# A change to a kernel

A Trainium2 kernel in raw Bass. Each change is traced through the code before it is run; then its result is given, and at the end why.

## The inputs

From the reference program:

~~~python
kernel_name = 'mk_audio_tower_d1_tok_audfeat512_r4_f85d8a'
~~~

The reference program's inputs, by name, type and shape:

~~~text
x: float32 [8, 375, 128]
L0_tok_W_z: float32 [128, 128, 2]
L0_tok_b_z: float32 [128]
L0_tok_W_f: float32 [128, 128, 2]
L0_tok_b_f: float32 [128]
L0_tok_W_o: float32 [128, 128, 2]
L0_tok_b_o: float32 [128]
L0_attn_pos_emb: float32 [511, 128]
L0_attn_ln_w: float32 [128]
L0_attn_ln_b: float32 [128]
L0_attn_Wq: float32 [128, 128]
L0_attn_bq: float32 [128]
L0_attn_Wk: float32 [128, 128]
L0_attn_bk: float32 [128]
L0_attn_Wv: float32 [128, 128]
L0_attn_bv: float32 [128]
L0_attn_Wo: float32 [128, 128]
L0_attn_bo: float32 [128]
L0_attn_Wp: float32 [128, 128]
L0_attn_pos_bias_u: float32 [128]
L0_attn_pos_bias_v: float32 [128]
L0_ffn_gate_w: float32 [128, 16]
L0_ffn_routing_bias: float32 [16]
L0_ffn_w1: float32 [16, 128, 1365]
L0_ffn_w2: float32 [16, 128, 1365]
L0_ffn_w3: float32 [16, 1365, 128]
L0_ffn_sw1: float32 [128, 1365]
L0_ffn_sw2: float32 [128, 1365]
L0_ffn_sw3: float32 [1365, 128]
~~~

## The kernel

This version passes the check below. Parts that the changes do not touch are left out, as marked.

~~~python
from contextlib import ExitStack
import numpy as np
import concourse.bass as bass
from concourse import mybir
F32 = mybir.dt.float32
F32R = mybir.dt.float32r
I32 = mybir.dt.int32
U32 = mybir.dt.uint32
ALU = mybir.AluOpType
ACT = mybir.ActivationFunctionType
AX = mybir.AxisListType
P = 128
B = 8
T_IN = 375
T = T_IN - 1
NT = 3
TP = NT * P
T_LAST = T - (NT - 1) * P
X_LAST = T_IN - (NT - 1) * P
D = 128
NH = 8
HD = D // NH
NPAIR = NH // 2
# ... lines 24 to 26 left out
TOPK = 4
# ... lines 28 to 31 left out
UNITS = NH * NT
NTILES = B * NT
GT = 2 * P
ROUTED = (B * T * TOPK + E * (GT - 1)) // GT
ROUTED += ROUTED % 2
SHARED = NTILES * P // GT
REGION = -(-(B * T + GT) // GT) * GT
# ... lines 39 to 41 left out
class Steps:
    def __init__(self, engine, sem, alone=None):
        self.engine, self.sem, self.alone, self.base, self.n = engine, sem, alone, 0, 0
# ... lines 45 to 52 left out
    def leave(self, turns, per_turn):
        assert self.n == per_turn, (self.n, per_turn)
        self.base, self.n = self.outer + turns * per_turn, 0
def wait(engine, sem, value, alone=None):
    if not (isinstance(value, int) and value <= 0):
        engine.wait_ge(sem, value)
        if alone is not None and not isinstance(value, int):
            engine.sem_inc(alone, 1)
POS_AT = {s: [s - 4] for s in range(4, 20)}
POS_AT.update({s: [2 * s - 24, 2 * s - 23] for s in range(20, 24)})
def side_jobs(prev, nxt):
# ... lines 64 to 82 stand in the diff
        def sb(name, shape, dt=F32):
            return ctx.enter_context(nc.sbuf_tensor(name, shape, dt))
        def sem(name):
            return ctx.enter_context(nc.semaphore(name))
        bank = [ctx.enter_context(nc.psum_tensor(f"bank{i}", [P, 512], F32)) for i in range(8)]
        pos_dram = nc.dram_tensor("pos_scores", (NH, TP * POSW), F32).ap()
        xg_dram = nc.dram_tensor("dispatched_x", (XG_ROWS, D), F32).ap()
        xs_dram = nc.dram_tensor("shared_x", (NTILES * P, D), F32).ap()
        yg_dram = nc.dram_tensor("routed_y", (ROUTED * GT, D), F32).ap()
        ys_dram = nc.dram_tensor("shared_y", (NTILES * P, D), F32).ap()
# ... lines 93 to 95 left out
        head_rows = sb("head_rows", [NH, D])
        template = sb("template", [P, 4, P])
        spread_q_hi = sb("spread_q_hi", [P, NPAIR, P], F32R)
        spread_q_lo = sb("spread_q_lo", [P, NPAIR, P], F32R)
        spread_k_hi = sb("spread_k_hi", [P, NPAIR, P], F32R)
        spread_k_lo = sb("spread_k_lo", [P, NPAIR, P], F32R)
# ... lines 102 to 107 left out
        zeros = sb("zeros", [P, 2, D])
# ... lines 109 to 122 left out
        cols = sb("cols", [P, 9])
        qbias = sb("qbias", [P, 2])
        bv_row = sb("bv_row", [P, D])
# ... lines 126 to 128 left out
        hnT = sb("hnT", [P, B * TP])
# ... lines 130 to 145 left out
        hnb = sb("hnb", [P, TP])
        t_qu = sb("t_qu", [P, TP])
        t_qv = sb("t_qv", [P, TP])
        t_k = sb("t_k", [P, 512])
        hi_qu, lo_qu = sb("hi_qu", [P, TP], F32R), sb("lo_qu", [P, TP], F32R)
        hi_qv, lo_qv = sb("hi_qv", [P, TP], F32R), sb("lo_qv", [P, TP], F32R)
        hi_k, lo_k = sb("hi_k", [P, 512], F32R), sb("lo_k", [P, 512], F32R)
        qu_stack = sb("qu_stack", [P, NPAIR, TP], F32R)
        qv_stack = sb("qv_stack", [P, NPAIR, TP], F32R)
        k_stack = sb("k_stack", [P, NPAIR, TP], F32R)
# ... lines 156 to 164 left out
        probsT = sb("probsT", [P, 2, NT, TP])
# ... lines 166 to 172 left out
        top_v = sb("top_v", [P, NT, 8])
        top_i = sb("top_i", [P, NT, 8], U32)
        top_f = sb("top_f", [P, NT, TOPK])
# ... lines 176 to 178 left out
        before = sb("before", [P, NT + 1, E])
        place = sb("place", [P, NT, E])
        slot_f = sb("slot_f", [P, NT * TOPK])
        slot_i = sb("slot_i", [P, NT * TOPK], I32)
        all_slot = sb("all_slot", [P, NTILES, TOPK])
        all_expert = sb("all_expert", [P, NTILES, TOPK])
        all_top = sb("all_top", [P, NTILES, TOPK])
# ... lines 186 to 207 left out
        w3s = [view(flatten, [P, FC, D]),
               view(pos_out[:, :, :, :].rearrange("p a b c -> p (a b c)"), [P, FC, D])]
# ... lines 210 to 216 left out
        room2 = probsT[:, :, :, :].rearrange("p a b c -> p (a b c)")
        gathered = hnT[:, 0:2 * NT * TOPK * D].rearrange("p (s t d) -> p s t d", s=2, t=NT * TOPK)
# ... lines 219 to 227 left out
        conv_ps, conv_sb = sem("conv_ps"), sem("conv_sb")
        hT_ready, h_ps = sem("hT_ready"), sem("h_ps")
        var_ready, rstd_ready = sem("var_ready"), sem("rstd_ready")
        n2_ready, n2_ps, hn_ready = sem("n2_ready"), sem("n2_ps"), sem("hn_ready")
        hx_ready, hx_done = sem("hx_ready"), sem("hx_done")
# ... lines 233 to 239 stand in the diff
        content_ps, scored, probs_ready = sem("content_ps"), sem("scored"), sem("probs_ready")
        probsT_ps, probsT_sb, av_done = sem("probsT_ps"), sem("probsT_sb"), sem("av_done")
        inv_ready, oT_copied = sem("inv_ready"), sem("oT_copied")
        h2_ready, x2_ready, h2_kept = sem("h2_ready"), sem("x2_ready"), sem("h2_kept")
        x2_stored, chosen_ready = sem("x2_stored"), sem("chosen_ready")
# ... lines 245 to 257 left out
        def shifted(h, t):
            base = pos_dram[h:h + 1, 0:TP * POSW]
            return bass.AP(base.tensor, base.offset + T + t * P * NPOS, [[NPOS, P], [1, T]])
# ... lines 261 to 263 left out
        def _(sp):
# ... lines 265 to 270 left out
            for i, n in enumerate(["tok_b_z", "tok_b_f", "tok_b_o", "attn_bq", "attn_bk", "attn_pos_bias_u",
                                   "attn_pos_bias_v", "attn_ln_w", "attn_ln_b"]):
                sp.dma_start(cols[:, i:i + 1], a[n].rearrange("(p o) -> p o", o=1)).then_inc(weights_in, 16)
            for dst, n in ((bv_row, "attn_bv"), (bo_row, "attn_bo"), (rb_row, "ffn_routing_bias")):
                src = a[n].rearrange("(o n) -> o n", o=1)
                sp.dma_start(dst[:, :], src.to_broadcast([P, src.shape[1]])).then_inc(weights_in, 16)
            sp.dma_start(gate_w[:, :], a["ffn_gate_w"]).then_inc(weights_in, 16)
            def load_x(b):
# ... lines 279 to 281 left out
                sp.dma_start(x_in[0:X_LAST, NT - 1, :], a["x"][bass.ds(b, 1), (NT - 1) * P:T_IN, :].rearrange(
                    "o p d -> (o p) d")).then_inc(x_loaded, 16)
            load_x(0)
            with sp.Fori(1, B) as b:
                load_x(b)
            def write_pos(b, h):
                wait(sp, pos_sb, UNITS * b + NT * h + NT, sp_gate)
                wait(sp, pos_read[h % 4], 16 * NT * (2 * b - 1 + h // 4))
                sp.dma_start(pos_rows[:, h, :].rearrange("(t p) w -> p t w", p=P), pos_out[:, h % 2, :, :]).then_inc(
                    pos_written[h % 2], 16)
            def read_pos(b, h):
                wait(sp, scored, UNITS * b + NT * (h - 3))
                wait(sp, pos_written[h % 2], 16 * (4 * b + h // 2 + 1))
                for t in range(NT):
                    sp.dma_start(pos_in[:, h % 4, t, :], shifted(h, t)).then_inc(pos_read[h % 4], 16)
            def sp_body(b, att, prev, nxt):
                order = []
                if nxt:
                    done = {m: s for s, ms in POS_AT.items() for m in ms}
                    order += [(done[NT * h + NT - 1] + 0.5, write_pos, b + 1, h) for h in range(NH)]
                if att:
                    order += [(NT * h + 2.2, read_pos, b, h + 4) for h in range(4)]
                if nxt:
                    order += [(NT * h + 2.2 if att else 23.6 + h, read_pos, b + 1, h - 4) for h in range(4, NH)]
                if prev:
                    order += [(12.1, None, b, 0)]
                for _, what, bb, h in sorted(order, key=lambda o: o[0]):
                    if what is not None:
                        what(bb, h)
                        continue
                    wait(sp, x2_ready, bb)
                    sp.dma_start(xs_dram[bass.ds((bb - 1) * TP, TP), :].rearrange("(t p) d -> p t d", p=P),
# ... lines 314 to 321 stand in the diff
            sp.wait_ge(scattered, 16 * B * NT * TOPK)
            for e in range(E):
                row = sp.value_load(pad_row[0:1, e:e + 1], min_val=0, max_val=ZERO_ROW - GT)
                sp.dma_start(xg_dram[bass.ds(row, GT), :].rearrange("(t p) d -> p t d", p=P), zeros[:, :, :]).then_inc(pads_written, 16)
            sp.dma_start(xg_dram[ZERO_ROW:ZERO_ROW + GT, :].rearrange("(t p) d -> p t d", p=P), zeros[:, :, :]).then_inc(pads_written, 16)
# ... lines 327 to 332 left out
            def load_routed(j, s):
                wait(sp, y_ps, j - 1, sp_gate)
                wait(sp, xe_ps, j - 1, sp_gate)
                e = sp.value_load(table[0:1, 0, bass.ds(j, 1)], min_val=0, max_val=E - 1)
                row = sp.value_load(table[0:1, 1, bass.ds(j, 1)], min_val=0, max_val=ZERO_ROW)
                sp.dma_start(xe[:, s, :, :], xg_dram[bass.ds(row, GT), :].rearrange("(t p) d -> p t d", p=P)).then_inc(xe_loaded[s], 16)
                load_weights(s, a["ffn_w1"][bass.ds(e, 1), :, :].rearrange("o d f -> (o d) f"),
                             a["ffn_w2"][bass.ds(e, 1), :, :].rearrange("o d f -> (o d) f"),
                             a["ffn_w3"][bass.ds(e, 1), 0:(FC - 1) * P, :].rearrange("o (c p) d -> p (o c) d", p=P),
                             a["ffn_w3"][bass.ds(e, 1), (FC - 1) * P:F, :].rearrange("o p d -> (o p) d"))
            def store_y(j, s, dram, row):
                sp.wait_ge(y_rows_ready, j + 1)
                sp.dma_start(dram[bass.ds(row, GT), :].rearrange("(t p) d -> p t d", p=P), y_rows[:, s, :, :]).then_inc(y_stored[s], 16)
            load_routed(0, 0)
            load_routed(1, 1)
            with sp.Fori(0, ROUTED // 2 - 1) as i:
# ... lines 349 to 351 left out
            def load_shared(j, s):
                wait(sp, xe_ps, ROUTED + j - 1)
                sp.dma_start(xe[:, s, :, :], xs_dram[bass.ds(j * GT, GT), :].rearrange("(t p) d -> p t d", p=P)).then_inc(xe_loaded[s], 16)
# ... lines 355 to 369 left out
            def load_shared_rows(b, s):
                wait(sp, combined, b - 1)
                sp.dma_start(shared_in[:, s, :].rearrange("p (t d) -> p t d", t=NT),
                             ys_dram[bass.ds(b * TP, TP), :].rearrange("(t p) d -> p t d", p=P)).then_inc(shared_loaded[s], 16)
            def store_out(b):
                sp.wait_ge(combined, b + 1)
                rows = out[bass.ds(b, 1), :, :]
                sp.dma_start(rows[:, 0:(NT - 1) * P, :].rearrange("o (t p) d -> p (o t) d", p=P),
                             total[:, bass.ds(b, 1), 0:(NT - 1) * D].rearrange("p o (t d) -> p (o t) d", d=D)).then_inc(out_stored, 16)
                sp.dma_start(rows[:, (NT - 1) * P:T, :].rearrange("o p d -> (o p) d"),
                             total[0:T_LAST, bass.ds(b, 1), (NT - 1) * D:TP].rearrange("p o d -> p (o d)")).then_inc(out_stored, 16)
# ... lines 381 to 390 left out
        def _(pool):
            g = nc.gpsimd
            step = Steps(pool, pool_step, pool_gate)
            def pw(sem_, value):
                wait(pool, sem_, value, pool_gate)
# ... lines 396 to 411 left out
            step.did(g.affine_select(out=head_rows[:], in_=head_rows[:], compare_op=ALU.is_ge, fill=0.0, base=HD - 1,
                                     pattern=[[-1, D]], channel_multiplier=HD))
            for n, spread in enumerate((spread_q_hi, spread_q_lo, spread_k_hi, spread_k_lo)):
                for j in range(NPAIR):
# ... lines 416 to 424 left out
            step.did(g.memset(hT[:, T:TP], 0.0))
            step.did(g.memset(probs[:, :, T:TP], 0.0))
# ... lines 427 to 429 left out
            step.did(g.affine_select(out=valid[:], in_=ones[:, 0:NT * TOPK], compare_op=ALU.is_gt, fill=0.0, base=T,
                                     pattern=[[-P, NT], [0, TOPK]], channel_multiplier=-1))
            step.did(g.affine_select(out=dump_rows[:], in_=dump_rows[:], compare_op=ALU.is_ge, fill=0.0, base=-T,
# ... lines 433 to 435 left out
            def inverse_root(n):
                pw(var_ready, n + 1)
                step.did(g.tensor_scalar_add(vareps[:], mv[:, :, 1], EPS))
                step.settle()
                g.tensor_tensor(rstd[:], vareps[:], minus_half[:], ALU.pow).then_inc(rstd_ready, 1)
            def pool_mixer(b):
                inverse_root(2 * b)
                inverse_root(2 * b + 1)
                pw(hx_ready, b + 1)
# ... lines 445 to 458 stand in the diff
                pool_mixer(b)
# ... lines 460 to 506 stand in the diff
                pw(y_stored[s], 16 * ROUTED // 2)
            pw(weights_ready, 1)
            def gather(b, s):
                pw(combined, b - 1)
                for t in range(NT):
                    for k in range(TOPK):
                        c = t * TOPK + k
                        step.did(g.tensor_copy(slot_i[:, c:c + 1], y_index[:, bass.ds(b * NT + t, 1), k]))
                        step.settle()
                        pool.indirect_dma_start(gathered[:, s, c, :], None, yg_dram[:, :],
                                                bass.IndirectOffsetOnAxis(slot_i[:, c:c + 1], 0)).then_inc(gather_done[s], 16)
            gather(0, 0)
            pw(gather_done[0], 16 * NT * TOPK)
            gather(1, 1)
            PER = 2 * NT * TOPK
            with pool.Fori(1, B // 2) as i:
                step.enter(i - 1, PER)
                for s in range(2):
                    pw(gather_done[1 - s], 16 * NT * TOPK * (i + s))
                    gather(2 * i + s, s)
            step.leave(B // 2 - 1, PER)
        @block.tensor
        def _(pe):
            mm, tr = nc.tensor.matmul, nc.tensor.transpose
# ... lines 531 to 543 left out
            mm(bank[4][:, :], wT[:, 10, :], posT[:, :], start=True, stop=True).then_inc(setup_ps, 1)
            pe.wait_ge(split_ready, 1)
            for j in range(NPAIR):
                wait(pe, setup_sb, 5 + j)
                mm(bank[5][:, :], spread_k_hi[:, j, :], hi_k[:, :], start=True, stop=False)
                mm(bank[5][:, :], spread_k_lo[:, j, :], lo_k[:, :], start=False, stop=True).then_inc(setup_ps, 1)
            def pe_mixer(b):
# ... lines 551 to 556 left out
                for i in range(3):
                    mm(bank[1 + i][:, 0:T], wT[:, 2 * i, :], xT[:, 0:T], start=True, stop=False)
                    mm(bank[1 + i][:, 0:T], wT[:, 2 * i + 1, :], xT[:, 1:T_IN], start=False, stop=True).then_inc(conv_ps, 1)
# ... lines 560 to 570 left out
            pe.wait_ge(hn_ready, B)
            mi = bank[7]
            def side(b, pos_in_list, name, j):
                index = jobs_before(b) + pos_in_list
                wait(pe, misc_free, index)
                if name == "q":
                    pe.wait_ge(hnb_ready, b + 2)
# ... lines 578 to 580 left out
                elif name == "v":
                    for t in range(NT):
                        ins = mm(mi[:, t * P:(t + 1) * P], hnb[:, t * P:(t + 1) * P], wT[:, 8, :], start=True, stop=True)
                elif name in ("sqv", "squ", "sk"):
                    hi, lo, sh, sl = {"sqv": (hi_qv, lo_qv, spread_q_hi, spread_q_lo),
                                      "squ": (hi_qu, lo_qu, spread_q_hi, spread_q_lo),
                                      "sk": (hi_k, lo_k, spread_k_hi, spread_k_lo)}[name]
                    if j == 0:
                        pe.wait_ge(split_ready, 3 * b + {"sqv": 5, "squ": 6, "sk": 7}[name])
                    mm(mi[:, 0:TP], sh[:, j, :], hi[:, 0:TP], start=True, stop=False)
                    ins = mm(mi[:, 0:TP], sl[:, j, :], lo[:, 0:TP], start=False, stop=True)
                elif name == "rt":
                    pe.wait_ge(inv_ready, b)
                    for t in range(NT):
                        ins = tr(mi[0:NH, t * P:(t + 1) * P], inv_rowsum[:].rearrange("p (h t) -> p t h", t=NT)[:, t, :], ident[:])
                elif name == "rb":
                    ins = mm(mi[:, 0:TP], head_rows[:, :], inv_T[:, :], start=True, stop=True)
                elif name == "wo":
                    for t in range(NT):
                        ins = mm(mi[:, t * P:(t + 1) * P], oT[:, t * P:(t + 1) * P], wT[:, 9, :], start=True, stop=True)
                elif name == "x2t":
                    pe.wait_ge(x2_ready, b)
                    for t in range(NT):
                        ins = tr(mi[:, t * P:(t + 1) * P], x2[:, t, :], ident[:])
                elif name == "gate":
                    for t in range(NT):
                        ins = mm(mi[:, t * E:(t + 1) * E], x2T[:, t * P:(t + 1) * P], gate_w[:, :], start=True, stop=True)
                elif name == "count":
                    pe.wait_ge(chosen_ready, b)
                    flat = chosen[:, :, :].rearrange("p t e -> p (t e)")
                    mm(mi[:, 0:NT * E], tri[:, :], flat, start=True, stop=True)
                    ins = mm(mi[:, NT * E:2 * NT * E], ones[:, :], flat, start=True, stop=True)
                ins.then_inc(misc_ps, 1)
# ... lines 614 to 630 stand in the diff
                            pair, half = h1 // 2, 64 * (h1 % 2)
                            if m % (2 * NT) == 0:
                                pe.wait_ge(misc_free, jobs_before(b) + where["sqv", pair] + 1)
# ... lines 634 to 649 stand in the diff
                            wait(pe, oT_copied, b)
                        for c in range(NT):
                            rows = P if c < NT - 1 else T_LAST
                            ins = mm(bank[6][:, 0:TP], v_diag[0:rows, c, hh, :], probsT[0:rows, hh % 2, c, :],
                                     start=hh == 0 and c == 0, stop=hh == NH - 1 and c == NT - 1)
# ... lines 655 to 662 stand in the diff
            def chunks(c):
                return [k for k in (2 * c, 2 * c + 1) if k < FC]
            def width(k):
                return P if k < FC - 1 else F_LAST
            def transposes(j, s, n):
                pe.wait_ge(xe_loaded[s], 16 * n)
# ... lines 669 to 678 left out
            def tile(j, s, ws, n, w_count, after, before_this):
# ... lines 680 to 683 left out
                def down(c):
                    pe.wait_ge(gated_ready, PAIRS * j + c + 1)
                    for i, k in enumerate(chunks(c)):
                        ins = mm(bank[4 + s][:, 0:GT], w3s[ws][0:width(k), k, :], gated[0:width(k), c % 2, i * GT:(i + 1) * GT],
# ... lines 688 to 718 left out
        def _(act):
# ... lines 720 to 722 left out
            for n in range(3):
                act.wait_ge(pe_ready, n + 1)
                w = 4 if n < 2 else 3
                nc.scalar.copy(wT[:, 4 * n:4 * n + w, :].rearrange("p a b -> p (a b)"), bank[n][:, 0:w * P]).then_inc(setup_sb, 1)
            act.wait_ge(pe_ready, 4)
            act.wait_ge(consts_ready, 1)
            nc.scalar.copy(posT[:, 0:NPOS], bank[3][:, 0:NPOS]).then_inc(setup_sb, 1)
            act.wait_ge(weights_in, 16 * N_SMALL)
            step.did(nc.scalar.mul(qbias[:, :], cols[:, 5:7], -0.25))
            step.did(nc.scalar.mul(fz[:, 0:1], cols[:, 3:4], -0.25))
            step.settle()
            f(qbias[:, :], qbias[:, :], ACT.Identity, bias=fz[:, 0:1]).then_inc(setup_sb, 1)
            act.wait_ge(pe_ready, 5)
            nc.scalar.copy(t_k[:, :], bank[4][:, :]).then_inc(t_ready, 1)
            for j in range(NPAIR):
                act.wait_ge(pe_ready, 6 + j)
                nc.scalar.copy(p_stack[:, j, :], bank[5][:, :]).then_inc(setup_sb, 1)
            def act_mixer(b):
                act.wait_ge(xT_ps, b + 1)
                nc.scalar.copy(xT[:, 0:T_IN], bank[0][:, 0:T_IN]).then_inc(xT_sb, 1)
                for i, fn in enumerate((ACT.Tanh, ACT.Sigmoid, ACT.Sigmoid)):
# ... lines 744 to 746 left out
                    f(gates[:, i, :], bank[1 + i][:, 0:T], fn, bias=cols[:, i:i + 1]).then_inc(conv_sb, 1)
                act.wait_ge(n2_ps, b + 1)
                f(hnT[:, bass.ds(b * TP, TP)], bank[5][:, 0:TP], ACT.Identity, bias=cols[:, 8:9],
                  scale=cols[:, 7:8]).then_inc(hn_ready, 1)
            act_mixer(0)
            with act.Fori(1, B) as b:
                act_mixer(b)
            mi = bank[7]
            def act_side(b, i, name, j):
                n = jobs_before(b) + i
                if name == "q":
# ... lines 758 to 771 stand in the diff
                    nc.scalar.copy(dst[:, j, :], mi[:, 0:TP]).then_inc(misc_free, 1)
# ... lines 773 to 779 stand in the diff
                    u = UNITS * b + s
                    if att and s < UNITS:
                        act.wait_ge(scored, u + 1)
                        wait(act, probsT_ps, u - 1)
                        if s == 0:
                            wait(act, inv_ready, b)
# ... lines 786 to 809 stand in the diff
            f(all_top[:, :, :], all_top[:, :, :], ACT.Exp).then_inc(top_exp, 1)
            PAIRS = (FC + 1) // 2
            def act_tile(j, s):
                for c in range(PAIRS):
                    full = 2 * c + 1 < FC
# ... lines 815 to 823 left out
                nc.scalar.copy(yT[:, s, :], bank[4 + s][:, 0:GT]).then_inc(y_sb, 1)
            act_tile(0, 0)
            act_tile(1, 1)
            with act.Fori(1, (ROUTED + SHARED) // 2) as i:
# ... lines 828 to 830 left out
        def _(dve):
# ... lines 832 to 841 left out
            def normalise(dst, srcs, n, sem_):
                dve.wait_ge(rstd_ready, n + 1)
                for t, src in enumerate(srcs):
                    ins = v.tensor_scalar(dst[:, t, :], src, mv[:, t, 0:1], rstd[:, t:t + 1], ALU.subtract, ALU.mult)
                    if sem_ is None:
                        step.did(ins)
                if sem_ is not None:
                    ins.then_inc(sem_, 1)
            def dve_mixer(b):
# ... lines 851 to 857 left out
                v.tensor_tensor(hT[:, 0:T], cell[:, :], gates[:, 2, :], ALU.mult).then_inc(hT_ready, 1)
# ... lines 859 to 866 left out
                v.tensor_tensor(hx_part[:, :], bank[4][:, 0:TP], x1[:, :, :].rearrange("p t d -> p (t d)"), ALU.add).then_inc(hx_ready, 1)
# ... lines 868 to 871 left out
            PER = 2 + 3 + 3 + 3
            with dve.Fori(0, B) as b:
                step.enter(b, PER)
                dve_mixer(b)
            step.leave(B, PER)
            mi = bank[7]
            def dve_side(b, i, name):
                n = jobs_before(b) + i
                if name not in ("v", "rt", "rb", "wo", "gate", "count"):
                    return
                dve.wait_ge(misc_ps, n + 1)
# ... lines 883 to 891 stand in the diff
                    dve.wait_ge(oT_copied, b)
                    v.tensor_tensor(oT[:, :], oT_raw[:, :], mi[:, 0:TP], ALU.mult).then_inc(misc_free, 1)
                elif name == "wo":
                    wait(dve, h2_kept, 4 * (b - 1))
                    wait(dve, x2_stored, 16 * (b - 1))
                    wait(dve, scattered, 16 * NT * TOPK * (b - 1))
                    v.tensor_tensor(h2[:, :, :].rearrange("p t d -> p (t d)"), mi[:, 0:TP],
                                    HX[:, bass.ds(b - 1, 1), :].rearrange("p o d -> p (o d)"), ALU.add).then_inc(misc_free, 1)
                    dve.wait_ge(misc_free, n + 1)
# ... lines 901 to 903 left out
                elif name == "gate":
                    v.tensor_tensor(logits[:, :, :], mi[:, 0:NT * E].rearrange("p (t e) -> p t e", t=NT),
                                    rb_row[:, :].unsqueeze(1).to_broadcast([P, NT, E]), ALU.add).then_inc(misc_free, 1)
                    wait(dve, misc_free, n + 1, dve_gate)
                    for t in range(NT):
                        step.did(v.max(top_v[:, t, :], logits[:, t, :]))
                    step.settle(dve_gate)
                    for t in range(NT):
                        step.did(v.max_index(top_i[:, t, :], top_v[:, t, :], logits[:, t, :]))
                    step.settle()
                    step.did(v.tensor_copy(top_f[:, :, :], top_i[:, :, 0:TOPK]))
                    step.settle()
                    flat = top_f[:, :, :].rearrange("p t k -> p (t k)")
                    step.did(v.tensor_tensor(onehot[:, :, :], flat.unsqueeze(2).to_broadcast([P, NT * TOPK, E]),
                                             iota_e[:, :].unsqueeze(1).to_broadcast([P, NT * TOPK, E]), ALU.is_equal))
                    step.settle()
                    step.did(v.tensor_tensor(onehot[:, :, :], onehot[:, :, :],
                                             valid[:, :].unsqueeze(2).to_broadcast([P, NT * TOPK, E]), ALU.mult))
                    step.settle()
                    v.tensor_reduce(chosen[:, :, :], onehot[:, :, :].rearrange("p (t k) e -> p t e k", t=NT), AX.X,
                                    ALU.add).then_inc(chosen_ready, 1)
                elif name == "count":
                    for t in range(NT):
                        step.did(v.tensor_tensor(before[:, t + 1, :], before[:, t, :], mi[:, (NT + t) * E:(NT + t + 1) * E], ALU.add))
                        step.settle()
                    step.did(v.tensor_tensor(place[:, :, :], before[:, 0:NT, :], mi[:, 0:NT * E].rearrange("p (t e) -> p t e", t=NT), ALU.add))
                    step.settle()
                    v.tensor_copy(before[:, 0, :], before[:, NT, :]).then_inc(misc_free, 1)
                    dve.wait_ge(misc_free, n + 1)
                    step.did(v.tensor_tensor(place[:, :, :], place[:, :, :], region_e[:, :].unsqueeze(1).to_broadcast([P, NT, E]), ALU.add))
                    step.settle()
                    step.did(v.tensor_tensor(picked[:, :, :].rearrange("p (t k) e -> p t k e", t=NT),
                                             onehot[:, :, :].rearrange("p (t k) e -> p t k e", t=NT),
                                             place[:, :, :].unsqueeze(2).to_broadcast([P, NT, TOPK, E]), ALU.mult))
                    step.settle()
                    step.did(v.tensor_reduce(slot_f[:, :], picked[:, :, :], AX.X, ALU.add))
                    step.settle()
# ... lines 941 to 947 stand in the diff
                for s in range(UNITS + 2):
                    u = UNITS * b + s
                    h, t = s // NT, s % NT
                    if s == 0 and prev:
                        dve.wait_ge(probs_ready, UNITS * b)
                        v.reciprocal(inv_rowsum[:, :], rowsum[:, :]).then_inc(inv_ready, 1)
                    if att and s < UNITS:
                        dve.wait_ge(content_ps, u + 1)
                        if t == 0:
                            dve.wait_ge(pos_read[h % 4], 16 * NT * (2 * b + h // 4 + 1))
                        wait(dve, probs_ready, u - 1, dve_gate)
# ... lines 959 to 981 stand in the diff
                step.did(ins)
                step.settle()
            total_e = before[:, 0, :]
            chain(v.tensor_scalar(count_i[:, :], total_e, float(GT - 1), None, ALU.add))
            chain(v.tensor_scalar(count_i[:, :], count_i[:, :], GT.bit_length() - 1, None, ALU.logical_shift_right))
            chain(v.tensor_copy(tiles_f[:, :], count_i[:, :]))
            chain(v.tensor_tensor_scan(tiles_end[:, :], ones[:, 0:E], tiles_f[:, :], 0.0, ALU.mult, ALU.add))
            chain(v.tensor_tensor(tiles_f[:, :], tiles_end[:, :], tiles_f[:, :], ALU.subtract))
            chain(v.scalar_tensor_tensor(out=shift_e[:, :], in0=tiles_f[:, :], scalar=-float(GT), in1=region_e[:, :],
                                         op0=ALU.mult, op1=ALU.add))
            chain(v.tensor_tensor(pad_row[:, :], before[0:1, 0, :], region_e[0:1, :], ALU.add))
            tiles3 = iota_tile[:, :].unsqueeze(2).to_broadcast([1, 64, E])
            chain(v.tensor_tensor(tile_cmp[:, :, :], tiles3, tiles_end[0:1, :].unsqueeze(1).to_broadcast([1, 64, E]), ALU.is_ge))
            chain(v.tensor_reduce(tile_e[:, :], tile_cmp[:, :, :], AX.X, ALU.add))
            chain(v.tensor_scalar(table[:, 0, :], tile_e[:, :], float(E - 1), None, ALU.min))
            chain(v.tensor_tensor(tile_cmp[:, :, :], tile_e[:, :].unsqueeze(2).to_broadcast([1, 64, E]),
                                  iota_e[0:1, :].unsqueeze(1).to_broadcast([1, 64, E]), ALU.is_equal))
            chain(v.tensor_tensor(tile_cmp[:, :, :], tile_cmp[:, :, :], shift_e[0:1, :].unsqueeze(1).to_broadcast([1, 64, E]), ALU.mult))
            chain(v.tensor_reduce(tile_row[:, :], tile_cmp[:, :, :], AX.X, ALU.add))
            chain(v.scalar_tensor_tensor(out=tile_row[:, :], in0=iota_tile[:, :], scalar=float(GT), in1=tile_row[:, :],
                                         op0=ALU.mult, op1=ALU.add))
            chain(v.tensor_scalar(tile_fix[:, :], tile_row[:, :], -1.0, float(ZERO_ROW), ALU.mult, ALU.add))
            chain(v.tensor_scalar(tile_e[:, :], tile_e[:, :], float(E), None, ALU.is_ge))
            chain(v.tensor_tensor(tile_fix[:, :], tile_fix[:, :], tile_e[:, :], ALU.mult))
            v.tensor_tensor(table[:, 1, :], tile_row[:, :], tile_fix[:, :], ALU.add).then_inc(table_ready, 1)
            dve.wait_ge(h2_kept, 4 * B)
            v.tensor_tensor(all_weight[:, :, :], all_top[:, :, :], all_top[:, :, 0:1].to_broadcast([P, NTILES, TOPK]),
# ... lines 1009 to 1011 left out
            v.tensor_copy(all_top[:, :, :], all_weight[:, :, :]).then_inc(top_shifted, 1)
# ... lines 1013 to 1074 left out
            PER = 2 * (1 + NT * TOPK)
# ... lines 1076 to 1080 left out
DVE_PER_BATCH = 3 + (3 + 3 + 1 + 1 + 1) + (3 + 1 + 1 + 1 + 1 + 1)
# ... lines 1082 to 1095 left out
~~~

## The check

Each version is built for the chip and then run in the instruction-level simulator with its race detector on. The run must end, and the outputs must be finite and agree with the reference within bounds. A version can fail by a data race, a semaphore race, a deadlock, NaN or inf, wrong values, a read of memory that it has not written, or a refusal by the build. The simulator fills memory that was never written with NaN and refuses most reads of bytes that still belong to an earlier tile. The race detector takes semaphore waits and drains, with what follows from them, as order. Queue order serves between TensorE's matmuls and transposes, except in the row-tile case below; on another engine it does not order a compute instruction's write after an earlier compute instruction's read, whatever the distance. It also counts as data races, when nothing orders them, two engines on one PSUM bank and 32-partition quadrant, reads included; two matmuls from different row tiles of one tiling mode into one bank and quadrant; and two Pool instructions in which different Q7 cores both read or both write the same 16 partitions, the cores being counted from each operand's start partition. A wait on an engine's compute instruction covers its earlier compute instructions. Most reads of SBUF or PSUM bytes last written under another tensor's name are refused, padding included.

## Change 1, to the kernel above

~~~diff
--- before.py
+++ after.py
@@ -64,19 +64,23 @@
     jobs = []
     if nxt:
         jobs += [(0, "q", 0), (1, "k", 0), (2, "v", 0), (3, "sqv", 0), (6, "sk", 0), (7, "squ", 0), (8, "sqv", 1),
-                 (12, "sk", 1), (13, "squ", 1), (14, "sqv", 2), (17, "sqv", 3), (18, "sk", 2), (19, "squ", 2),
+                 (12, "sk", 1), (14, "sqv", 2), (15, "squ", 1), (17, "sqv", 3), (18, "sk", 2), (19, "squ", 2),
                  (24, "sk", 3), (25, "squ", 3)]
     if prev:
-        jobs += [(4, "rt", 0), (5, "rb", 0), (9, "wo", 0), (11, "x2t", 0), (15, "gate", 0), (21, "count", 0)]
+        jobs += [(4, "rt", 0), (5, "rb", 0), (9, "wo", 0), (11, "x2t", 0), (13, "gate", 0), (16, "count", 0)]
     return sorted(jobs, key=lambda j: j[0])
 J_NEXT, J_PREV = len(side_jobs(False, True)), len(side_jobs(True, False))
 J_FULL = J_NEXT + J_PREV
+LOOP = B - 3
 def jobs_before(b):
     if isinstance(b, int) and b <= 0:
         return J_NEXT * (b + 1)
     if isinstance(b, int) and b == B:
         return 2 * J_NEXT + (B - 2) * J_FULL + J_PREV
     return 2 * J_NEXT + (b - 1) * J_FULL
+def stacked_before(b, pair):
+    prev = not (isinstance(b, int) and b <= 1)
+    return [(n, j) for _, n, j in side_jobs(prev, True)].index(("squ", pair)) + 1
 def build(nc, a, out):
     ctx = ExitStack()
     with ctx:
@@ -233,7 +237,7 @@
         misc_ps, misc_free = sem("misc_ps"), sem("misc_free")
         hnb_ready = sem("hnb_ready")
         t_ready, split_ready = sem("t_ready"), sem("split_ready")
-        v_ready, v_diag_ready = sem("v_ready"), sem("v_diag_ready")
+        v_diag_ready = sem("v_diag_ready")
         pos_ps, pos_sb = sem("pos_ps"), sem("pos_sb")
         pos_written = [sem(f"pos_written{i}") for i in range(2)]
         pos_read = [sem(f"pos_read{i}") for i in range(4)]
@@ -314,8 +318,9 @@
                                  x2[:, :, :]).then_inc(x2_stored, 16)
             sp_body(-1, False, False, True)
             sp_body(0, True, False, True)
-            with sp.Fori(1, B - 1) as b:
+            with sp.Fori(1, 1 + LOOP) as b:
                 sp_body(b, True, True, True)
+            sp_body(B - 2, True, True, True)
             sp_body(B - 1, True, True, False)
             sp_body(B, False, True, False)
             sp.wait_ge(table_ready, 1)
@@ -445,14 +450,14 @@
                 g.tensor_tensor(HX[:, bass.ds(b, 1), :].rearrange("p o (t d) -> p (o t) d", d=D),
                                 hx_part[:].rearrange("p (t d) -> p t d", d=D),
                                 bo_row[:, :].unsqueeze(1).to_broadcast([P, NT, D]), ALU.add).then_inc(hx_done, 1)
-            def split(n, t, hi, lo, w):
-                pw(t_ready, n)
+            def split(sem_, n, t, hi, lo, w):
+                pw(sem_, n)
                 g.tensor_copy(hi[:, 0:w], t[:, 0:w]).then_inc(pool_step, 1)
                 step.n += 1
                 step.settle()
                 g.tensor_tensor(lo[:, 0:w], t[:, 0:w], hi[:, 0:w].bitcast(F32), ALU.subtract).then_inc(split_ready, 1)
             pw(weights_in, 16 * N_SMALL)
-            split(1, t_k, hi_k, lo_k, 512)
+            split(t_ready, 1, t_k, hi_k, lo_k, 512)
             PER = 2
             with pool.Fori(0, B) as b:
                 step.enter(b, PER)
@@ -460,47 +465,48 @@
             step.leave(B, PER)
             def diag(b, h):
                 pw(av_done, NH * (b - 1) + h + 1)
-                pw(v_ready, b + 1)
+                pw(misc_free, jobs_before(b - 1) + 3)
                 g.tensor_copy(v_diag[:, :, h, h * HD:(h + 1) * HD], v_rows[:, :, h * HD:(h + 1) * HD]).then_inc(v_diag_ready, 1)
+            def copy_hn(b):
+                pw(misc_ps, jobs_before(b - 2) + 3) if not isinstance(b, int) or b >= 1 else None
+                pw(hn_ready, b + 1)
+                g.tensor_copy(hnb[:, :], hnT[:, bass.ds(b * TP, TP)]).then_inc(hnb_ready, 1)
             def pool_body(b, att, prev, nxt):
-                if nxt:
-                    pw(misc_ps, jobs_before(b))
-                    pw(hn_ready, b + 2)
-                    g.tensor_copy(hnb[:, :], hnT[:, bass.ds((b + 1) * TP, TP)]).then_inc(hnb_ready, 1)
-                if att and not (isinstance(b, int) and b == 0):
-                    diag(b, NH - 1)
+                started = not (isinstance(b, int) and b <= 0)
                 if nxt:
                     pw(misc_ps, jobs_before(b) + 1)
-                    split(3 * b + 5, t_qv, hi_qv, lo_qv, TP)
-                    split(3 * b + 6, t_qu, hi_qu, lo_qu, TP)
-                    split(3 * b + 7, t_k, hi_k, lo_k, TP)
-                heads = range(NH if not att else NH - 1) if nxt else []
-                rooted = not prev
-                for h in heads:
-                    if h >= 2 and not rooted:
-                        inverse_root(2 * B + b - 1)
-                        rooted = True
+                    split(t_ready, b + 3, t_qv, hi_qv, lo_qv, TP)
+                    split(misc_free, jobs_before(b) + 1, t_qu, hi_qu, lo_qu, TP)
+                    split(misc_free, jobs_before(b) + 2, t_k, hi_k, lo_k, TP)
+                if att and started:
+                    for h in range(NH - 3, NH):
+                        diag(b, h)
+                if prev:
+                    inverse_root(2 * B + b - 1)
+                heads = list(range(NH - 3 if att else NH)) if nxt else []
+                for h in heads[:3]:
                     diag(b + 1, h)
-                if not rooted:
-                    inverse_root(2 * B + b - 1)
                 if prev:
                     pw(slot_ready, b)
                     g.tensor_copy(H2[:, bass.ds(b - 1, 1), :].rearrange("p o (t d) -> p (o t) d", d=D), h2[:, :, :]).then_inc(h2_kept, 1)
-                    g.tensor_copy(all_top[:, bass.ds((b - 1) * NT, NT), :], top_v[:, :, 0:TOPK]).then_inc(h2_kept, 1)
-                    g.tensor_copy(all_expert[:, bass.ds((b - 1) * NT, NT), :], top_f[:, :, :]).then_inc(h2_kept, 1)
-                    g.tensor_copy(all_slot[:, bass.ds((b - 1) * NT, NT), :].rearrange("p t k -> p (t k)"), slot_f[:, :]).then_inc(h2_kept, 1)
                     for t in range(NT):
                         for k in range(TOPK):
                             c = t * TOPK + k
                             pool.indirect_dma_start(xg_dram[:, :], bass.IndirectOffsetOnAxis(slot_i[:, c:c + 1], 0),
                                                     x2[:, t, :], None).then_inc(scattered, 16)
+                for h in heads[3:]:
+                    diag(b + 1, h)
+                if nxt and not (isinstance(b, int) and b >= B - 2):
+                    copy_hn(b + 2)
             PER = 4
+            copy_hn(0)
             pool_body(-1, False, False, True)
             pool_body(0, True, False, True)
-            with pool.Fori(1, B - 1) as b:
+            with pool.Fori(1, 1 + LOOP) as b:
                 step.enter(b - 1, PER)
                 pool_body(b, True, True, True)
-            step.leave(B - 2, PER)
+            step.leave(LOOP, PER)
+            pool_body(B - 2, True, True, True)
             pool_body(B - 1, True, True, False)
             pool_body(B, False, True, False)
             for s in range(2):
@@ -614,17 +620,22 @@
             def pe_body(b, att, prev, nxt):
                 jobs = side_jobs(prev, nxt)
                 where = {(name, j): i for i, (_, name, j) in enumerate(jobs)}
+                started = not (isinstance(b, int) and b <= 0)
                 for s in range(UNITS + 2):
                     u = UNITS * b + s
-                    h, t = s // NT, s % NT
-                    if att and s < UNITS:
-                        wait(pe, scored, u - 1)
-                        pair, half = h // 2, 64 * (h % 2)
-                        mm(bank[s % 2][:, 0:T], qu_stack[half:half + 64, pair, t * P:(t + 1) * P],
-                           k_stack[half:half + 64, pair, 0:T], start=True, stop=True).then_inc(content_ps, 1)
                     for i, (at, name, j) in enumerate(jobs):
                         if at == s:
                             side(b, i, name, j)
+                    if (att and s < UNITS - 1) or (nxt and s == UNITS - 1):
+                        h, t = (s + 1) // NT % NH, (s + 1) % NT
+                        pair, half = h // 2, 64 * (h % 2)
+                        wait(pe, scored, u)
+                        if h % 2 == 0 and t == 0 and s == UNITS - 1:
+                            pe.wait_ge(misc_free, jobs_before(b) + where["squ", 0] + 1)
+                        elif h % 2 == 0 and t == 0:
+                            pe.wait_ge(misc_free, jobs_before(b - 1) + stacked_before(b, pair))
+                        mm(bank[(s + 1) % 2][:, 0:T], qu_stack[half:half + 64, pair, t * P:(t + 1) * P],
+                           k_stack[half:half + 64, pair, 0:T], start=True, stop=True).then_inc(content_ps, 1)
                     if nxt:
                         for m in POS_AT.get(s, []):
                             h1, t1 = m // NT, m % NT
@@ -634,16 +645,15 @@
                             wait(pe, pos_sb, UNITS * (b + 1) + m - 1)
                             mm(bank[2 + m % 2][:, :], qv_stack[half:half + 64, pair, t1 * P:(t1 + 1) * P],
                                p_stack[half:half + 64, pair, :], start=True, stop=True).then_inc(pos_ps, 1)
-                    started = not (isinstance(b, int) and b <= 0)
                     if (att and 1 <= s < UNITS) or (s == 0 and started):
                         wait(pe, probs_ready, u)
                         wait(pe, probsT_sb, u - 2)
                         for c in range(NT):
                             ins = tr(bank[4 + (s + 1) % 2][:, c * P:(c + 1) * P], probs[:, (s + 1) % 2, c * P:(c + 1) * P], ident[:])
                         ins.then_inc(probsT_ps, 1)
-                    if (att and s >= 4 and s % NT == 1 and s < UNITS) or (s == 1 and started):
-                        gh = NH * b + (s - 4) // NT
-                        hh = (s - 4) // NT % NH
+                    if (att and s >= 5 and s % NT == 2 and s < UNITS) or (s == 2 and started):
+                        gh = NH * b + (s - 5) // NT
+                        hh = (s - 5) // NT % NH
                         wait(pe, probsT_sb, NT * gh + NT)
                         pe.wait_ge(v_diag_ready, gh + 1)
                         if hh == 0:
@@ -655,8 +665,9 @@
                         ins.then_inc(av_done, 1)
             pe_body(-1, False, False, True)
             pe_body(0, True, False, True)
-            with pe.Fori(1, B - 1) as b:
+            with pe.Fori(1, 1 + LOOP) as b:
                 pe_body(b, True, True, True)
+            pe_body(B - 2, True, True, True)
             pe_body(B - 1, True, True, False)
             pe_body(B, False, True, False)
             PAIRS = (FC + 1) // 2
@@ -758,14 +769,10 @@
                     act.wait_ge(misc_ps, n + 1)
                     wait(act, split_ready, 3 * b + 4)
                     f(t_qv[:, :], mi[:, 0:TP], ACT.Identity, bias=qbias[:, 1:2], scale=-0.25).then_inc(t_ready, 1)
-                    f(t_qu[:, :], mi[:, 0:TP], ACT.Identity, bias=qbias[:, 0:1], scale=-0.25).then_inc(t_ready, 1)
-                    act.wait_ge(t_ready, 3 * b + 6)
-                    nc.scalar.copy(act_done[:, 0:1], qbias[:, 0:1]).then_inc(misc_free, 1)
+                    f(t_qu[:, :], mi[:, 0:TP], ACT.Identity, bias=qbias[:, 0:1], scale=-0.25).then_inc(misc_free, 1)
                 elif name == "k":
                     act.wait_ge(misc_ps, n + 1)
-                    f(t_k[:, 0:TP], mi[:, 0:TP], ACT.Identity, bias=cols[:, 4:5]).then_inc(t_ready, 1)
-                    act.wait_ge(t_ready, 3 * b + 7)
-                    nc.scalar.copy(act_done[:, 0:1], qbias[:, 0:1]).then_inc(misc_free, 1)
+                    f(t_k[:, 0:TP], mi[:, 0:TP], ACT.Identity, bias=cols[:, 4:5]).then_inc(misc_free, 1)
                 elif name in ("sqv", "squ", "sk"):
                     act.wait_ge(misc_ps, n + 1)
                     dst = {"sqv": qv_stack, "squ": qu_stack, "sk": k_stack}[name]
@@ -773,7 +780,6 @@
                 elif name == "x2t":
                     act.wait_ge(misc_ps, n + 1)
                     nc.scalar.copy(x2T[:, :], mi[:, 0:TP]).then_inc(misc_free, 1)
-            act_done = sb("act_done", [P, 1])
             def act_body(b, att, prev, nxt):
                 jobs = side_jobs(prev, nxt)
                 for s in range(UNITS + 2):
@@ -786,24 +792,23 @@
                         f(probs[:, s % 2, 0:T], score[:, s % 2, :], ACT.Exp, bias=least[:, s % 2:s % 2 + 1], scale=-1.0,
                           accum_out=rowsum[:, s:s + 1]).then_inc(probs_ready, 1)
                     if nxt:
-                        for m in POS_AT.get(s, []):
+                        for m in POS_AT.get(s - 1, []):
                             h1, t1 = m // NT, m % NT
                             act.wait_ge(pos_ps, UNITS * (b + 1) + m + 1)
                             if t1 == 0:
-                                n = 4 * (b + 1) + h1 // 2
-                                wait(act, pos_written[h1 % 2], 16 * n)
+                                wait(act, pos_written[h1 % 2], 16 * (4 * (b + 1) + h1 // 2))
                             nc.scalar.copy(pos_out[:, h1 % 2, t1, 1:POSW], bank[2 + m % 2][:, 0:NPOS]).then_inc(pos_sb, 1)
-                    if s == 2 and prev:
+                    if s == 3 and prev:
                         act.wait_ge(av_done, NH * b)
-                        wait(act, misc_free, jobs_before(b - 1) + J_FULL - J_NEXT if False else 0)
                         nc.scalar.copy(oT_raw[:, :], bank[6][:, 0:TP]).then_inc(oT_copied, 1)
                     for i, (at, name, j) in enumerate(jobs):
                         if at == s:
                             act_side(b, i, name, j)
             act_body(-1, False, False, True)
             act_body(0, True, False, True)
-            with act.Fori(1, B - 1) as b:
+            with act.Fori(1, 1 + LOOP) as b:
                 act_body(b, True, True, True)
+            act_body(B - 2, True, True, True)
             act_body(B - 1, True, True, False)
             act_body(B, False, True, False)
             act.wait_ge(top_shifted, 1)
@@ -883,9 +888,7 @@
                 if name == "v":
                     wait(dve, v_diag_ready, NH * (b + 1))
                     v.tensor_tensor(v_rows[:, :, :], mi[:, 0:TP].rearrange("p (t d) -> p t d", t=NT),
-                                    bv_row[:, :].unsqueeze(1).to_broadcast([P, NT, D]), ALU.add).then_inc(v_ready, 1)
-                    dve.wait_ge(v_ready, b + 2)
-                    v.memset(dve_done[:, :], 0.0).then_inc(misc_free, 1)
+                                    bv_row[:, :].unsqueeze(1).to_broadcast([P, NT, D]), ALU.add).then_inc(misc_free, 1)
                 elif name == "rt":
                     v.tensor_copy(inv_T[:, :], mi[0:NH, 0:TP]).then_inc(misc_free, 1)
                 elif name == "rb":
@@ -941,7 +944,6 @@
                     step.did(v.tensor_tensor(slot_f[:, :], slot_f[:, :], dump_rows[:, :], ALU.add))
                     step.settle()
                     v.tensor_copy(slot_i[:, :], slot_f[:, :]).then_inc(slot_ready, 1)
-            dve_done = sb("dve_done", [P, 1])
             def dve_body(b, att, prev, nxt):
                 jobs = side_jobs(prev, nxt)
                 started = not (isinstance(b, int) and b <= 0)
@@ -959,23 +961,23 @@
                         v.tensor_tensor_reduce(out=score[:, s % 2, :], in0=bank[s % 2][:, 0:T], in1=pos_in[:, h % 4, t, :],
                                                scale=1.0, scalar=3.0e38, op0=ALU.add, op1=ALU.min,
                                                accum_out=least[:, s % 2:s % 2 + 1]).then_inc(scored, 1)
-                    if (att and 1 <= s < UNITS) or (s == 0 and started):
-                        hh, tt = (s - 1) // NT % NH, (s - 1) % NT
-                        dve.wait_ge(probsT_ps, u)
-                        if tt == 0:
-                            wait(dve, av_done, (u - 1 - tt) // NT - 1 if isinstance(u, int) else NH * b + hh - 1)
-                        v.tensor_copy(probsT[:, hh % 2, :, tt * P:(tt + 1) * P],
-                                      bank[4 + (s + 1) % 2][:, 0:TP].rearrange("p (c q) -> p c q", c=NT)).then_inc(probsT_sb, 1)
                     for i, (at, name, j) in enumerate(jobs):
                         if at == s:
                             dve_side(b, i, name)
-            PER = 3 + 3 + 3 + 3 + 4 + 4 + 3 - 3 + 0
+                    if (att and 2 <= s < UNITS) or (s < 2 and started):
+                        hh, tt = (s - 2) // NT % NH, (s - 2) % NT
+                        dve.wait_ge(probsT_ps, u - 1)
+                        if tt == 0:
+                            wait(dve, av_done, NH * b + hh - 1)
+                        v.tensor_copy(probsT[:, hh % 2, :, tt * P:(tt + 1) * P],
+                                      bank[4 + s % 2][:, 0:TP].rearrange("p (c q) -> p c q", c=NT)).then_inc(probsT_sb, 1)
             dve_body(-1, False, False, True)
             dve_body(0, True, False, True)
-            with dve.Fori(1, B - 1) as b:
+            with dve.Fori(1, 1 + LOOP) as b:
                 step.enter(b - 1, DVE_PER_BATCH)
                 dve_body(b, True, True, True)
-            step.leave(B - 2, DVE_PER_BATCH)
+            step.leave(LOOP, DVE_PER_BATCH)
+            dve_body(B - 2, True, True, True)
             dve_body(B - 1, True, True, False)
             dve_body(B, False, True, False)
             def chain(ins):
~~~

### Trace

1. Hunks in order.
 - `side_jobs`: squ1 moves 13→15, gate 15→13, count 21→16. `LOOP = B - 3` = 5 and `stacked_before` are new.
 - `v_ready` is gone.
 - SP: Fori(1, 6) plus a straight body 6.
 - Pool: `split` takes a semaphore; `copy_hn` is new; `diag` waits on `misc_free`; heads 5–7 move to the next body; three `h2_kept` copies (all_top, all_expert, all_slot) go.
 - PE: content matmuls run one slot early in bank[(s+1)%2]; the AV slot moves by one.
 - ACT: q and k release `misc_free` directly; pos copies come one slot later; the oT_raw copy moves to s=3.
 - DVE: v releases `misc_free`; probsT copies come one slot later, after the side job; a dead `PER` goes.

2. Job counts. J_NEXT = 15, J_PREV = 6, J_FULL = 21. Bodies −1, 0, 1, 2 start at jobs 0, 15, 30, 51. In every list with nxt, q, k, v hold indices 0, 1, 2, since rt comes at 4. So "jobs_before + 3" means "v done" whatever prev is.

3. `t_ready` and splits. Setup gives t_ready 1 and split_ready 1. Each body's q now adds one t_ready, so body −1 reaches 2 = b+3. `split(misc_free, jobs_before(b) + 1, t_qu` waits for q's ACT release, and +2 for k's. Split numbers 2, 3, 4 in body −1 match PE's `3 * b + {"sqv": 5, "squ": 6, "sk": 7}`. Is t_qv covered, having its own increment? The wait on t_ready covers it, and the later misc_free increment on ACT covers both reads of bank 7. ACT's rewrite of the t buffers sits behind `wait(act, split_ready, 3 * b + 4)`. Closed.

4. hnb. `copy_hn(0)` gives hnb_ready 1, wanted by body −1. Body −1 ends with copy_hn(1), waiting misc_ps 0+3, so q, k and v have read the old hnb. Body 0: copy_hn(2) waits 15+3. Loop bodies 1..5: copy_hn(3..7). Body 6 copies none and wants hnb_ready 8; copies 0..7 make 8. Closed.

5. `diag` in the loop. At b=1 the symbolic jobs_before(0) gives 30 − 21 = 9, so the wait is 12, while v of body 0 ends at 18. Too low by itself. But Pool has already passed diag(1, 0) in body 0 with the integer form, 15+3 = 18, and misc_ps ≥ 31 in this body. Ordered all the same.

6. `stacked_before` for pair 1 at b=1: index 14 in the full list, so 9+15 = 24; body 0's squ1 is its job 9, needing 15+10 = 25. One short. The content matmul for that pair is at s=5 of body 1, after the q job, whose `wait(pe, misc_free, index)` demanded 30. Covered by PE's own earlier wait. Pair 0 at s=23 uses the current body's squ0 index. Closed.

7. Banks of the early content. Unit u+1 goes into the bank of unit u−1, under `wait(pe, scored, u)`, so u−1 has been read. The stacks: sk_j comes at 6j+6 and pair j's last content is now issued at 6j+4; squ1 at 15 is after 10. ACT's write waits for misc_ps of a later PE instruction. Closed.

8. Transposes and probsT. PE at s transposes unit u−1 into bank 4+(s+1)%2; DVE at s reads unit u−2 from bank 4+s%2 after probsT_ps ≥ u−1. PE's rewrite waits probsT_sb ≥ u−2. AV of head 0 at s=5 needs probsT_sb 3; DVE gives it at s=4. The last head at s=2 of the next body needs 24b, given at its s=1. Closed.

9. Could the v job deadlock? DVE at s=2 waits v_diag_ready 8(b+1), so Pool must do diag(b, 7), which wants av_done 8b, the AV at s=2 of body b. PE issues the v matmul and then that AV; only sqv at s=3 waits for v's release. No cycle. The later order in Pool, inverse_root and then slot_ready, is fed by wo and count, which need no later diag of that body.

10. Pool steps: three splits and one inverse_root make 4 = PER, so `step.leave(LOOP, PER)` holds. DVE's step instructions are not altered in the printed lines.

11. Now the removed copies. Pool had four increments of `h2_kept` per body with prev; after the diff only `g.tensor_copy(H2[...], h2[:, :, :]).then_inc(h2_kept, 1)` is left. The waits that went with four are `wait(dve, h2_kept, 4 * (b - 1))` in wo and `dve.wait_ge(h2_kept, 4 * B)` before all_weight. Were these changed? Neither is in a hunk. Does another added line increment h2_kept? None does; the hunks add no such increment, and no other printed line has one.

12. By hand. Body 1: wo waits 4·0 = 0 and goes on; gate and count follow, slot_ready reaches 1, Pool copies H2, h2_kept = 1. Body 2: DVE at s=9 waits h2_kept ≥ 4. Pool in body 2 passes its splits and diag(2, 5..7) and then stops in inverse_root on var_ready, whose statistics DVE computes after wo; its next h2_kept increment stands behind that and behind `pw(slot_ready, b)`, from DVE's count job. h2_kept stays at 1. PE's x2t waits for x2_ready 2 (or misc_free), ACT for misc_ps, SP for scored or x2_ready. Nothing can move.

13. Further places. Even past wo, `4 * B` = 32 would never come, since eight bodies give 8. Behind that, all_top, all_expert and all_slot have no printed writer left; ACT's `f(all_top[:, :, :], all_top[:, :, :], ACT.Exp)` would use unwritten bytes. Those reads stand after waits that never end. The rewrites of top_v, top_f and slot_f by DVE's next batch also lose nothing, as no Pool reader of them is left in the printed lines.

14. Weighing. Bank sharing, stack reuse and the release of misc_free close on the printed waits, so no earlier race is seen in bodies −1 to 1. The missing increments stop DVE in body 2 on every schedule. The unwritten all_* buffers would come much later. No name or operand that the build would refuse was found. The forecast is a deadlock at the wo job of body 2, with DVE waiting for h2_kept 4 while it stands at 1.

Verdict before the run: it deadlocks (chance of passing: 3 in 100).

### Result

The version deadlocked.

~~~text
DeadlockException: Deadlock detected!
simulate(): machine quiescent with 11 timeline(s) still parked — deadlock:
  Core 0: DVE waits for PL, PL waits for DVE.
  The program has branches, so an instruction said to be still to come may never run.
  Core 0: DVE is stuck at I-5579 (RegisterAlu, just before kernel.py:901): h2_kept (Sem148) is 1 and must be >= 4. PL I-1287 (TensorCopy, kernel.py:491) adds 1 on each pass of its loop, and PL is stuck in that loop at I-1253; 3 more instructions would add to it.
  Core 0: PL is stuck at I-1253 (EventSemaphore, just before kernel.py:443): var_ready (Sem117) is 17 and must be >= 18. DVE I-5603 (BNStatsAggregate, kernel.py:844) adds 1 on each pass of its loop, and DVE is stuck in that loop at I-5579; 3 more instructions would add to it.
  Core 0: ACT is stuck at I-4664 (EventSemaphore, just before kernel.py:792): scored (Sem139) is 58 and must be >= 59. DVE I-7082 (ISA, kernel.py:961) adds 1 on each pass of its loop, and DVE is stuck in that loop at I-5579; 71 more instructions would add to it.
  Core 0: SP is stuck at I-248 (EventSemaphore, just before kernel.py:294): pos_sb (Sem131) is 77 and must be >= 78. ACT I-4611 (TensorCopy, kernel.py:800) adds 1 on each pass of its loop, and ACT is stuck in that loop at I-4664; 47 more instructions would add
~~~

## Trying a fix

Steps 11 to 13 found this fault. DVE at line 901 has `h2_kept` 1 and needs 4, while PL waits for `var_ready` 18. Restoring the three removed copies supplies both the four increments per body and the contents of `all_top`, `all_expert` and `all_slot`; lowering the waits would leave those unwritten.

~~~diff
--- before.py
+++ after.py
@@ -490,4 +490,7 @@
                     pw(slot_ready, b)
                     g.tensor_copy(H2[:, bass.ds(b - 1, 1), :].rearrange("p o (t d) -> p (o t) d", d=D), h2[:, :, :]).then_inc(h2_kept, 1)
+                    g.tensor_copy(all_top[:, bass.ds((b - 1) * NT, NT), :], top_v[:, :, 0:TOPK]).then_inc(h2_kept, 1)
+                    g.tensor_copy(all_expert[:, bass.ds((b - 1) * NT, NT), :], top_f[:, :, :]).then_inc(h2_kept, 1)
+                    g.tensor_copy(all_slot[:, bass.ds((b - 1) * NT, NT), :].rearrange("p t k -> p (t k)"), slot_f[:, :]).then_inc(h2_kept, 1)
                     for t in range(NT):
                         for k in range(TOPK):
~~~

Four increments per body meet `4 * (b - 1)` in every `wo` and `4 * B` = 32 at the end. The copies follow `pw(slot_ready, b)`, so their sources are written, and the next `wo` waits for them before `gate` rewrites `top_v`. `PER` stays 4, since they are not steps. The risk is a race in the shifted schedule in bodies that the deadlock hid; the printed waits for stacks, banks and `hnb` appear to close. Chance of passing: 88 in 100.

The patched version passed the check.

The run confirms that the three copies end the deadlock and that the check finds no other fault behind it; nothing ran on a chip. The patch cures the fault and gives up only the dropping of these Pool copies. The other hunks passed together, none alone. At b = 1 the symbolic bounds, 12 in `diag` and 24 for pair 1 through `stacked_before`, remain too low by themselves and lean on the earlier waits of steps 5 and 6.

## Why change 1 failed

The rule comes from the code: a `wait_ge` must be reachable by the increments written for it. The two unchanged waits on `h2_kept` count four increments per body with prev. Before the change, the `H2` copy and the three saved copies supplied them, and the "wo" wait also kept DVE's later rewrites of `top_v`, `top_f` and `slot_f` behind their Pool readers.

A chip would hang too (not run): the semaphore values follow from the code alone, and the hang page of the Trainium skill gives unsatisfiable waits as a cause.

The trace in hindsight. The forecast of a deadlock was right. Steps 11 and 12 decided it.

False in step 12: "ACT for misc_ps" (it waits for scored 59); "SP for scored or x2_ready" (it waits for pos_sb 78); "PE's x2t waits for x2_ready 2 (or misc_free)" (x2t is at slot 11; by the code PE likely parks at slot 10's transposes, needing probsT_sb 56 with 55 done).

False in step 13: "no printed writer left" for all_top; `v.tensor_copy(all_top[:, :, :], all_weight[:, :, :])` is one, though it derives from the unfilled array. So ACT's `Exp`, which waits for `top_shifted` from that copy, would not read unwritten bytes, as the step says, but values derived from them; the first read of the unwritten `all_top` would be DVE's `tensor_tensor` into `all_weight`. The patched version has the copies back, so that second fault does not arise in it. False in step 1: "heads 5–7 move to the next body"; head 7 was already done there by `diag(b, NH - 1)`, so only heads 5 and 6 move.

The patched version passed with the stacks, banks and releases of the change as they were, which agrees with steps 4 to 9.

To carry over. When a change deletes instructions that carry `then_inc`, recount the increments per loop trip against every unchanged wait on that semaphore, and find who else writes the deleted outputs.
